# A change to a kernel

A Trainium2 kernel in raw Bass. Each change is traced through the code before it is run; then its result is given, and at the end why.

## The inputs

From the reference program:

~~~python
kernel_name = 'mk_gps_d1_gnn_r8_b3ac43'
~~~

The reference program's inputs, by name, type and shape:

~~~text
x: float32 [6250, 256]
src: int32 [100000]
dst: int32 [100000]
edge_weight: float32 [100000]
L0_gnn_Ws: float32 [4, 256, 64]
L0_gnn_bs: float32 [4, 64]
L0_gnn_aw: float32 [4, 129]
L0_gnn_ab: float32 [4]
L0_mix_ln1_w: float32 [256]
L0_mix_ln1_b: float32 [256]
L0_mix_Wx: float32 [256, 256]
L0_mix_bx: float32 [256]
L0_mix_Wq: float32 [32, 32]
L0_mix_Wk: float32 [32, 32]
L0_mix_Wv: float32 [32, 32]
L0_mix_Wo: float32 [256, 256]
L0_mix_bo: float32 [256]
L0_mix_ln2_w: float32 [256]
L0_mix_ln2_b: float32 [256]
L0_mix_W1: float32 [1024, 256]
L0_mix_b1: float32 [1024]
L0_mix_W2: float32 [256, 1024]
L0_mix_b2: float32 [256]
L0_ffn_Wg: float32 [256, 8]
L0_ffn_bg: float32 [8]
L0_ffn_W1: float32 [8, 256, 512]
L0_ffn_b1: float32 [8, 512]
L0_ffn_W2: float32 [8, 512, 256]
L0_ffn_b2: float32 [8, 256]
~~~

## The kernel

This version passes the check below. Parts that the changes do not touch are left out, as marked.

~~~python
from contextlib import ExitStack
import concourse.bass as bass
from concourse import mybir
F32 = mybir.dt.float32
I32 = mybir.dt.int32
BF16 = mybir.dt.bfloat16
ALU = mybir.AluOpType
ACT = mybir.ActivationFunctionType
AX = mybir.AxisListType.X
ds = bass.ds
P = 128
N = 6250
D = 256
T = -(-N // P)
LAST = N - (T - 1) * P
J = 7
G = T // J
GN = J * P
HALF = GN // 2
KC = D // P
GH, GO = 4, 64
FW = D + GH
FX = FW + GH
MH, MD = 8, 32
HID = 1024
# ... lines 26 to 31 stand in the diff
CB = 40
SC = CB // 2
NB = EC // CB
B = 8
CU = 2
UNIT = CU * P
UG = B // CU
CH = -(-(ECOUNT // UNIT + T) // (2 * UG)) * 2 * B
CI = CH // (2 * B)
CPP = CH // B
EPS = 1e-5
NEG = -1e30
assert T == G * J and NB * CB == EC and NB > G
def wait(eng, sem, count):
    eng.wait_ge(sem, count)
    if not isinstance(count, int):
        eng.nop(nofuse=True)
def norm_stats(nc, dve, act_go, act_done, count, src, st, mv, var, sd, r, nb):
    for j in range(J):
        nc.vector.bn_stats(st[:, j, :], src(j))
    dve.drain()
    for j in range(J):
        nc.vector.bn_aggr(mv[:, j, :], st[:, j, :])
    dve.drain()
    nc.vector.tensor_scalar(var[:, :], mv[:, :, 1], EPS, None, ALU.add).then_inc(act_go, 1)
    wait(dve, act_done, count)
    nc.vector.reciprocal(r[:, :], sd[:, :])
    dve.drain()
    return nc.vector.scalar_tensor_tensor(nb[:, :], mv[:, :, 0], -1.0, r[:, :], ALU.mult, ALU.mult)
def constants(nc, ctx, sb, sem):
    k = {}
    k["X"] = sb(ctx, "X", [P, T, D])
    k["scl"] = sb(ctx, "scl", [P, T, 4])
    k["a_src"] = sb(ctx, "a_src", [P, T, 3, GH], BF16)
    k["ident"] = sb(ctx, "ident", [P, P])
    k["ones"] = sb(ctx, "ones", [P, P])
    k["iota"] = sb(ctx, "iota", [P, P])
    k["awe"] = sb(ctx, "awe", [P, GH])
    k["tiles"] = sb(ctx, "tiles", [1, CH // CU + 4 * UG], I32)
    return k
def front(nc, k, d, dram, sb, ps, sem, keep):
    ctx = ExitStack()
    with ctx:
        X, scl, a_src, ident, ones, iota = (k[n] for n in ("X", "scl", "a_src", "ident", "ones", "iota"))
        order = sb(keep, "order", [EP, EC], I32)
# ... lines 77 to 82 left out
        k.update(order=order, rec=rec, tile_f=tile_f, carry=carry, kmax=kmax, stage_i=stage_i, stage_r=stage_r)
        k["E"] = E = sb(keep, "E", [EP, T, CB])
        k["S"] = S = sb(keep, "S", [EP, T, CB])
        k["seg"] = seg = sb(keep, "seg", [EP, T, CB], mybir.dt.bfloat16)
        k["pos"] = sb(keep, "pos", [EP, CB])
# ... lines 88 to 95 left out
        before = sb(ctx, "before", [P, P])
# ... lines 97 to 120 left out
        st = sb(ctx, "st", [P, J, 6])
        mv = sb(ctx, "mv", [P, J, 2])
        var = sb(ctx, "var", [P, J])
        sd = sb(ctx, "sd", [P, J])
        r = sb(ctx, "r", [P, 2, J])
        nb = sb(ctx, "nb", [P, 2, J])
# ... lines 127 to 137 left out
        pt = [ps(ctx, f"f_pt{i}", [P, 512]) for i in range(2)]
# ... lines 139 to 141 left out
        pb = ps(ctx, "f_pb", [P, 512])
        x_in, edges_in, weights_in = sem("x_in"), sem("edges_in"), sem("weights_in")
        consts_made, blocks_made, x_cleared = sem("consts_made"), sem("blocks_made"), sem("x_cleared")
        hist_done, counts_done, bases_done = sem("hist_done"), sem("counts_done"), sem("bases_done")
        sorted_ = k["sorted"] = sem("sorted_")
        scattered = k["scattered"] = [sem("scattered0"), sem("scattered1")]
        staged = k["staged"] = sem("staged")
        blank_made, blank_out = sem("blank_made"), sem("blank_out")
        ctile_made, ctile_out, tiles_in = sem("ctile_made"), sem("ctile_out"), sem("tiles_in")
        bias_made, folded, fold_kept = sem("bias_made"), sem("folded"), sem("fold_kept")
        var_go, sd_done, stats_go, xn_done, z_done = (sem(s) for s in ("var_go", "sd_done", "stats_go", "xn_done", "z_done"))
        turned, turned_kept, fe_prod, fe_kept = (sem(s) for s in ("turned", "turned_kept", "fe_prod", "fe_kept"))
        qk_prod, qk_kept, qsub, qexp, rows_ready = (sem(s) for s in ("qk_prod", "qk_kept", "qsub", "qexp", "rows_ready"))
        rows_out, rows_free = sem("rows_out"), sem("rows_free")
        k["rows_out"] = rows_out
        block = ctx.enter_context(nc.Block())
# ... lines 158 to 167 left out
            sp.dma_start(k["tiles"][0:1, UG:UG + CH // CU], dram["ctile"].unsqueeze(0)).then_inc(tiles_in, 16)
# ... lines 169 to 312 left out
            nc.vector.memset(k["tiles"][0:1, 0:UG], 0)
            nc.vector.memset(k["tiles"][0:1, UG + CH // CU:], 0)
# ... lines 315 to 413 left out
    E, S, seg, carry, tile_f, pos, pos_i, eq0 = (k[n] for n in ("E", "S", "seg", "carry", "tile_f", "pos", "pos_i", "eq0"))
# ... lines 415 to 438 left out
    nc.vector.scalar_tensor_tensor(out=k["order"][:, ds(b * CB, CB)], in0=pos_i[:, 1, :], scalar=float(CH),
                                   in1=pos_i[:, 2, :], op0=ALU.mult, op1=ALU.add).then_inc(k["sorted"], 1)
def scatter(nc, pool, k, dram, b, first):
    wait(pool, k["sorted"], b + 1)
    for slot in range(2):
# ... lines 444 to 453 left out
    ctx = ExitStack()
    with ctx:
        X, scl, ident, ones, iota, kmax = (k[n] for n in ("X", "scl", "ident", "ones", "iota", "kmax"))
        w1 = sb(ctx, "w1", [P, KC, HID])
        w2 = sb(ctx, "w2", [P, HC, D])
# ... lines 459 to 464 left out
        rows = sb(ctx, "m_rows", [P, 4, D])
# ... lines 466 to 468 left out
        st = sb(ctx, "m_st", [P, J, 6])
        mv = sb(ctx, "m_mv", [P, J, 2])
        var = sb(ctx, "m_var", [P, J])
        sd = sb(ctx, "m_sd", [P, J])
        r = sb(ctx, "m_r", [P, J])
        nb = sb(ctx, "m_nb", [P, J])
# ... lines 475 to 481 left out
        gT = sb(ctx, "gT", [P, HC, GN])
# ... lines 483 to 485 left out
        pt = [ps(ctx, f"m_pt{i}", [P, 512]) for i in range(2)]
        p1 = [ps(ctx, f"m_p1{i}", [P, 512]) for i in range(2)]
        p2 = [ps(ctx, f"m_p2{i}", [P, 512]) for i in range(2)]
# ... lines 489 to 493 left out
        block = ctx.enter_context(nc.Block())
# ... lines 495 to 507 left out
                sp.dma_start(tile[:, :, :], d[name].rearrange("(k p) n -> p k n", p=P)).then_inc(s["w_in"], 16)
# ... lines 509 to 526 left out
        def _(pool):
            with pool.Fori(G, NB) as b:
                scatter(nc, pool, k, dram, b, False)
            for slot in range(2):
                pool.wait_ge(k["scattered"][slot], NB * 16 * SC)
# ... lines 532 to 617 left out
            pe.sem_inc(s["g_made"], 2)
# ... lines 619 to 735 left out
def graph(nc, k, d, dram, sb, ps, sem):
    ctx = ExitStack()
    with ctx:
        X, a_src, ident, iota, awe = (k[n] for n in ("X", "a_src", "ident", "iota", "awe"))
        erec = sb(ctx, "erec", [P, CH + 2 * B, 4])
        acc = sb(ctx, "acc", [P, T, FW])
        hot = sb(ctx, "hot", [P, 2, B, P])
        hotT = sb(ctx, "hotT", [P, 2, B, P], BF16)
        rows = sb(ctx, "g_rows", [P, 2, B, FW])
# ... lines 745 to 758 left out
        block = ctx.enter_context(nc.Block())
        @block.sync
        def _(sp):
            sp.dma_start(erec[:, 0:CH, :], dram["rec"].rearrange("(p c) f -> p c f", p=P)).then_inc(s["rec_in"], 16)
            sp.wait_ge(s["rec_in"], 16)
        @block.gpsimd
        def _(pool):
            nc.gpsimd.memset(pad_i[:, :], 0.0).then_inc(s["pad_made"], 1)
            pool.wait_ge(s["pad_made"], 1)
            nc.gpsimd.affine_select(out=pad_i[:, :], in_=pad_i[:, :], compare_op=ALU.is_gt, fill=1.0,
                                    base=LAST, pattern=[[0, 1]], channel_multiplier=-1).then_inc(s["pad_made"], 1)
            pool.wait_ge(s["rec_in"], 16)
            pool.sem_inc(s["scaled"], 2)
            with pool.Fori(0, CI) as i:
                for u in range(2):
                    q = i * 2 + u
                    wait(pool, s["scaled"], q + 1)
                    nc.gpsimd.tensor_copy(gi[:, u, :], erec[:, ds(q * B, B), 0]).then_inc(s["idx_made"], 1)
                    wait(pool, s["idx_made"], q + 1)
                    for b in range(B):
                        nc.gpsimd.indirect_dma_start(rows[:, u, b, :], None, dram["feat"],
                                                     bass.IndirectOffsetOnAxis(gi[:, u, b:b + 1], 0))\
                            .then_inc(gathered[u], 16)
        @block.scalar
        def _(act):
            def keep_turned(q, u):
                wait(act, s["hot_turned"], q + 1)
                for n in range(2):
                    last = nc.scalar.copy(hotT[:, u, 4 * n:4 * n + 4, :].rearrange("p b e -> p (b e)"), pT[n][:, :])
                last.then_inc(s["hotT_kept"], 1)
            keep_turned(0, 0)
            with act.Fori(0, CI) as i:
                nc.scalar.activation(warm[:, 1:2], warm[:, 0:1], ACT.Exp)
                for u in range(2):
                    q = i * 2 + u
                    wait(act, s["sc_made"], q + 1)
                    nc.scalar.activation(wrows[:, u, :, D:FW], sc[:, u, :, :], ACT.Exp).then_inc(s["w_made"], 1)
                    keep_turned(q + 1, 1 - u)
        @block.tensor
        def _(pe):
            def turn(q, u):
# ... lines 800 to 812 left out
            def load_tiles(c0, n):
                _, regs = nc.values_load_multi_w_load_instructions(
                    k["tiles"][0:1, ds(c0, n)], engines=[pe.engine], min_val=0, max_val=T - 1,
                    skip_runtime_bounds_check_because="the tile numbers are clipped where the table is made")
                return regs
            pe.sem_inc(s["hotT_kept"], 1)
            pe.sem_inc(s["pre_made"], 2)
# ... lines 820 to 824 left out
            with pe.Fori(0, CI) as i:
                tiles = load_tiles(i * 2 * UG + 2 * UG, 2 * UG)
# ... lines 827 to 840 left out
        def _(dve):
            def make_hot(q, u):
                nc.vector.tensor_tensor(hot[:, u, :, :], iota[:, :].unsqueeze(1).broadcast_to([P, B, P]),
                                        erec[:, ds(q * B, B), 1].unsqueeze(2).broadcast_to([P, B, P]),
                                        ALU.is_equal).then_inc(s["hot_made"], 1)
# ... lines 846 to 855 left out
            def add_sums(q, tiles):
                for n in range(UG):
                    at = acc[:, ds(tiles[n], 1), :].rearrange("p a f -> p (a f)")
# ... lines 859 to 861 left out
                    nc.vector.tensor_tensor(at, at, pO[n][:, 0:FW], ALU.add).then_inc(s["acc_done"], 1)
# ... lines 863 to 875 left out
            def load_tiles(c0, n):
                _, regs = nc.values_load_multi_w_load_instructions(
                    k["tiles"][0:1, ds(c0, n)], engines=[dve.engine], min_val=0, max_val=T - 1,
                    skip_runtime_bounds_check_because="the tile numbers are clipped where the table is made")
                return regs
            with dve.Fori(0, CI) as i:
                tiles = load_tiles(i * 2 * UG, 2 * UG)
                for u in range(2):
# ... lines 884 to 894 left out
                    nc.vector.tensor_tensor(wrows[:, u, :, 0:D].rearrange("p b (h o) -> p b h o", o=GO),
                                            rows[:, u, :, 0:D].rearrange("p b (h o) -> p b h o", o=GO),
                                            wrows[:, u, :, D:FW].unsqueeze(3).broadcast_to([P, B, GH, GO]),
                                            ALU.mult).then_inc(s["scaled"], 1)
                    add_sums(q - 1, tiles[u * UG:(u + 1) * UG])
# ... lines 900 to 903 left out
            for g in range(G):
                t0 = g * J
                nc.vector.reciprocal(inv[:, :, :], acc[:, t0:t0 + J, D:FW])
                dve.drain()
                a4 = acc[:, t0:t0 + J, 0:D].rearrange("p j (h o) -> p j h o", o=GO)
                nc.vector.tensor_tensor(a4, a4, inv[:, :, :].unsqueeze(3).broadcast_to([P, J, GH, GO]), ALU.mult)
                dve.drain()
                nc.vector.tensor_tensor(X[:, t0:t0 + J, :], X[:, t0:t0 + J, :], acc[:, t0:t0 + J, 0:D], ALU.add)
# ... lines 912 to 1055 stand in the diff
                nc.vector.tensor_reduce(m1[:, :], eq[:, :, :], AX, ALU.max)
# ... lines 1057 to 1108 stand in the diff
        def sb(stack, name, shape, dt=F32):
            return stack.enter_context(nc.sbuf_tensor(name, shape, dt))
        def ps(stack, name, shape):
            return stack.enter_context(nc.psum_tensor(name, shape, F32))
        def sem(name):
            return ctx.enter_context(nc.semaphore(name))
        k = constants(nc, ctx, sb, sem)
        with ExitStack() as keep:
            front(nc, k, d, dram, sb, ps, sem, keep)
            mixer(nc, k, d, dram, sb, ps, sem)
        graph(nc, k, d, dram, sb, ps, sem)
        experts(nc, k, d, dram, sb, ps, sem)
def kernel(x, src, dst, edge_weight, L0_gnn_Ws, L0_gnn_bs, L0_gnn_aw, L0_gnn_ab, L0_mix_ln1_w, L0_mix_ln1_b,
           L0_mix_Wx, L0_mix_bx, L0_mix_Wq, L0_mix_Wk, L0_mix_Wv, L0_mix_Wo, L0_mix_bo, L0_mix_ln2_w, L0_mix_ln2_b,
           L0_mix_W1, L0_mix_b1, L0_mix_W2, L0_mix_b2, L0_ffn_Wg, L0_ffn_bg, L0_ffn_W1, L0_ffn_b1, L0_ffn_W2,
           L0_ffn_b2):
# ... lines 1125 to 1127 left out
    def a(v):
        return np.ascontiguousarray(np.asarray(v))
    def flip(v):
        return np.ascontiguousarray(np.asarray(v).T)
    def column(v):
        v = np.asarray(v)
        return a(np.moveaxis(v.reshape(v.shape[:-1] + (-1, P)), -1, 0))
    gws, gaw = np.asarray(L0_gnn_Ws), np.asarray(L0_gnn_aw)
    arrays = {
        "x": a(x), "src": a(src), "dst": a(dst), "edge_weight": a(edge_weight),
        "Ws": a(gws.transpose(1, 0, 2).reshape(D, GH * GO)), "WsT": a(gws.transpose(0, 2, 1).reshape(GH * GO, D)),
# ... lines 1139 to 1152 stand in the diff
         for n, v in arrays.items()}
    out = nc.dram_tensor("out_rows", (N, D), F32, kind="ExternalOutput").ap()
    build(nc, d, out)
    r = run(nc, [{f"in_{n}": v for n, v in arrays.items()}], core_ids=[0])
    return r.results[0]["out_rows"]
~~~

## The check

Each version is built for the chip and then run in the instruction-level simulator with its race detector on. The run must end, and the outputs must be finite and agree with the reference within bounds. A version can fail by a data race, a semaphore race, a deadlock, NaN or inf, wrong values, a read of memory that it has not written, or a refusal by the build. The simulator fills memory that was never written with NaN and refuses most reads of bytes that still belong to an earlier tile.

## Change 1, to the kernel above

~~~diff
--- before.py
+++ after.py
@@ -26,6 +26,15 @@
 HC = HID // P
 NE, EH, TOP = 8, 512, 2
 EHC = EH // P
+CAP = (T + 1) * P
+IDLE = NE * CAP
+NOWHERE = IDLE + P
+CT = (TOP * N + NE * (P - 1)) // P
+TU = 8
+ZS = 4
+TURNS = (CT - 1) // TU
+TABLE = CT + ZS - 1
+assert TURNS * TU == CT - 1 and TU % ZS == 0 and G % 2 == 1
 ECOUNT = 100000
 EP = 125
 EC = ECOUNT // EP
@@ -912,144 +921,204 @@
 def experts(nc, k, d, dram, sb, ps, sem):
     ctx = ExitStack()
     with ctx:
-        X, ident = k["X"], k["ident"]
-        w1 = sb(ctx, "e_w1", [P, NE, KC, EH])
-        w2 = sb(ctx, "e_w2", [P, NE, EHC, D])
+        hots = sb(ctx, "hots", [P, TOP, T, NE])
+        pos = sb(ctx, "pos_z", [P, TOP, T])
+        y_at = sb(ctx, "y_at", [P, TOP, T], I32)
+        tile_row = sb(ctx, "tile_row", [1, TABLE], I32)
+        tile_exp = sb(ctx, "tile_exp", [1, TABLE], I32)
+        with ExitStack() as wctx:
+            w = {"w1": sb(wctx, "e_w1", [P, NE, KC, EH]), "w2": sb(wctx, "e_w2", [P, NE, EHC, D]),
+                 "b1": sb(wctx, "e_b1", [P, NE, EH]), "b2": sb(wctx, "e_b2", [P, NE, D])}
+            route(nc, k, d, dram, sb, ps, sem, w, hots, pos, y_at, tile_row, tile_exp)
+            run_tiles(nc, k, dram, sb, ps, sem, w, tile_row, tile_exp)
+        combine(nc, k, dram, sb, sem, y_at)
+def route(nc, k, d, dram, sb, ps, sem, w, hots, pos, y_at, tile_row, tile_exp):
+    ctx = ExitStack()
+    with ctx:
+        X, ident, ones = k["X"], k["ident"], k["ones"]
         wg = sb(ctx, "wg", [P, KC, NE])
         bg = sb(ctx, "bg", [P, NE])
-        b1 = sb(ctx, "e_b1", [P, NE, EHC])
-        b2 = sb(ctx, "e_b2", [NE, D])
-        st = sb(ctx, "e_st", [P, J, 6])
-        mv = sb(ctx, "e_mv", [P, J, 2])
-        var = sb(ctx, "e_var", [P, J])
-        sd = sb(ctx, "e_sd", [P, J])
-        r = sb(ctx, "e_r", [P, J])
-        nb = sb(ctx, "e_nb", [P, J])
-        z = sb(ctx, "e_z", [P, J, D])
-        zT = sb(ctx, "e_zT", [P, KC, GN])
-        gT = sb(ctx, "e_gT", [P, EHC, GN])
+        st = sb(ctx, "e_st", [P, T, 6])
+        mv = sb(ctx, "e_mv", [P, T, 2])
+        var = sb(ctx, "e_var", [P, T])
+        sd = sb(ctx, "e_sd", [P, T])
+        r = sb(ctx, "e_r", [P, T])
+        nb = sb(ctx, "e_nb", [P, T])
+        z = sb(ctx, "e_z", [P, 2, J, D])
+        zT = sb(ctx, "e_zT", [P, J, D])
         gate = sb(ctx, "gate", [P, J, NE])
         rank_i = sb(ctx, "rank_i", [P, NE], I32)
         rank = sb(ctx, "rank", [P, NE])
         m1 = sb(ctx, "m1", [P, J])
         eq = sb(ctx, "eq", [P, J, NE])
-        hot1 = sb(ctx, "hot1", [P, J, NE])
-        mask = sb(ctx, "mask", [P, J, NE])
-        maskT = sb(ctx, "maskT", [NE, GN])
-        Y = sb(ctx, "Y", [P, J, D])
+        mask = sb(ctx, "mask", [P, J + 1, NE])
+        before = sb(ctx, "e_before", [P, P])
+        region_i = sb(ctx, "region_i", [P, NE], I32)
+        region = sb(ctx, "region", [P, NE])
+        base = sb(ctx, "base", [P, NE])
+        base_i = sb(ctx, "base_i", [P, NE], I32)
+        away_i = sb(ctx, "away_i", [P, 1], I32)
+        away = sb(ctx, "away", [P, 2])
+        valid = sb(ctx, "valid", [P, 1])
+        place = sb(ctx, "place", [P, J, NE])
+        chosen = sb(ctx, "chosen", [P, TOP, J, NE])
+        picked = sb(ctx, "picked", [P, TOP, J])
+        z_at = sb(ctx, "z_at", [P, 2, TOP, J], I32)
+        none = sb(ctx, "none", [P, D])
+        tiles_i = sb(ctx, "tiles_i", [P, NE], I32)
+        tiles = sb(ctx, "tiles_e", [P, NE])
+        tend = sb(ctx, "tend", [P, NE])
+        delta = sb(ctx, "delta", [P, NE])
+        step = sb(ctx, "step", [P, NE])
+        moved = sb(ctx, "moved", [P, TOP, T])
+        onesE = sb(ctx, "onesE", [P, NE])
+        tnum_i = sb(ctx, "tnum_i", [1, TABLE], I32)
+        tnum = sb(ctx, "tnum", [1, TABLE])
+        full = sb(ctx, "full", [1, TABLE, NE])
+        texp = sb(ctx, "texp", [1, TABLE])
+        trow = sb(ctx, "trow", [1, TABLE])
         pt = [ps(ctx, f"e_pt{i}", [P, 512]) for i in range(2)]
-        pg = ps(ctx, "e_pg", [P, 512])
-        pb = ps(ctx, "e_pb", [P, 512])
-        p1 = [ps(ctx, f"e_p1{i}", [P, 512]) for i in range(2)]
-        p2 = [ps(ctx, f"e_p2{i}", [P, 512]) for i in range(2)]
-        s = {n: sem("e_" + n) for n in ("w_in rank_made var_go sd_done stats z_made z_turned zT_kept gate_prod "
-                                        "mask_made mask_turned maskT_kept b_prod y_started h_prod g_made y_prod "
-                                        "y_kept out_made out_done out_free").split()}
+        pg = [ps(ctx, f"e_pg{i}", [P, 512]) for i in range(2)]
+        pr = ps(ctx, "e_pr", [P, 512])
+        s = {n: sem("e_" + n) for n in ("w_in gate_in consts var_go sd_done stats z_made z_turned zT_kept gate_prod "
+                                        "mask_made rank_prod sent_free at_made none_made base_made filled").split()}
+        sent = [sem("e_sent0"), sem("e_sent1")]
         block = ctx.enter_context(nc.Block())
         @block.sync
         def _(sp):
-            sp.dma_start(wg[:, :, :], d["Wg"].rearrange("(k p) n -> p k n", p=P)).then_inc(s["w_in"], 16)
-            sp.dma_start(bg[:, :], d["bg"].partition_broadcast(P)).then_inc(s["w_in"], 16)
-            sp.dma_start(b1[:, :, :], d["eb1_c"]).then_inc(s["w_in"], 16)
-            sp.dma_start(b2[:, :], d["eb2"]).then_inc(s["w_in"], 16)
+            sp.dma_start(wg[:, :, :], d["Wg"].rearrange("(k p) n -> p k n", p=P)).then_inc(s["gate_in"], 16)
+            sp.dma_start(bg[:, :], d["bg"].partition_broadcast(P)).then_inc(s["gate_in"], 16)
             for e in range(NE):
-                sp.dma_start(w1[:, e, :, :], d["eW1"][e].rearrange("(k p) n -> p k n", p=P)).then_inc(s["w_in"], 16)
-                sp.dma_start(w2[:, e, :, :], d["eW2"][e].rearrange("(k p) n -> p k n", p=P)).then_inc(s["w_in"], 16)
-            with sp.Fori(0, G - 1) as g:
-                wait(sp, s["out_made"], g + 1)
-                sp.dma_start(dram["out"][ds(g * GN, GN), :].rearrange("(j p) c -> p j c", p=P), Y[:, :, :])\
-                    .then_inc(s["out_done"], 16)
-                wait(sp, s["out_done"], g * 16 + 16)
-                sp.sem_inc(s["out_free"], 1)
-            sp.wait_ge(s["out_made"], G)
-            n0 = (G - 1) * GN
-            sp.dma_start(dram["out"][n0:n0 + (J - 1) * P, :].rearrange("(j p) c -> p j c", p=P),
-                         Y[:, 0:J - 1, :]).then_inc(s["out_done"], 16)
-            sp.dma_start(dram["out"][n0 + (J - 1) * P:N, :], Y[0:LAST, J - 1, :]).then_inc(s["out_done"], 16)
-            sp.wait_ge(s["out_done"], 16 * (G + 1))
+                sp.dma_start(w["w1"][:, e, :, :], d["eW1"][e].rearrange("(k p) n -> p k n", p=P)).then_inc(s["w_in"], 16)
+                sp.dma_start(w["w2"][:, e, :, :], d["eW2"][e].rearrange("(k p) n -> p k n", p=P)).then_inc(s["w_in"], 16)
+            sp.dma_start(w["b1"][:, :, :], d["eb1"].partition_broadcast(P)).then_inc(s["w_in"], 16)
+            sp.dma_start(w["b2"][:, :, :], d["eb2"].partition_broadcast(P)).then_inc(s["w_in"], 16)
+            sp.wait_ge(s["none_made"], 1)
+            sp.dma_start(dram["z"][IDLE:IDLE + P, :], none[:, :]).then_inc(s["filled"], 16)
+            sp.wait_ge(s["base_made"], 1)
+            _, ends = nc.values_load_multi_w_load_instructions(
+                base_i[0:1, :], engines=[sp.engine], min_val=0, max_val=IDLE - P,
+                skip_runtime_bounds_check_because="an expert's region is longer than the number of nodes")
+            sp.wait_ge(s["sent_free"], G + 2)
+            for e in range(NE):
+                sp.dma_start(dram["z"][ds(ends[e], P), :], none[:, :]).then_inc(s["filled"], 16)
+            sp.wait_ge(s["filled"], 16 * (NE + 1))
+            sp.wait_ge(s["w_in"], 16 * (2 * NE + 2))
         @block.gpsimd
         def _(pool):
-            nc.gpsimd.iota(rank_i[:, :], pattern=[[-1, NE]], base=NE, channel_multiplier=0).then_inc(s["rank_made"], 1)
+            nc.gpsimd.iota(rank_i[:, :], pattern=[[-1, NE]], base=NE, channel_multiplier=0).then_inc(s["consts"], 1)
+            nc.gpsimd.iota(region_i[:, :], pattern=[[CAP, NE]], base=0, channel_multiplier=0).then_inc(s["consts"], 1)
+            nc.gpsimd.iota(away_i[:, :], pattern=[[0, 1]], base=NOWHERE, channel_multiplier=1).then_inc(s["consts"], 1)
+            nc.gpsimd.iota(tnum_i[:, :], pattern=[[1, TABLE]], base=0, channel_multiplier=0).then_inc(s["consts"], 1)
+            nc.gpsimd.memset(before[:, :], 1.0).then_inc(s["consts"], 1)
+            nc.gpsimd.memset(valid[:, :], 1.0).then_inc(s["consts"], 1)
+            pool.wait_ge(s["consts"], 6)
+            nc.gpsimd.affine_select(out=before[:, :], in_=before[:, :], compare_op=ALU.is_gt, fill=0.0,
+                                    base=0, pattern=[[1, P]], channel_multiplier=-1).then_inc(s["consts"], 1)
+            nc.gpsimd.affine_select(out=valid[:, :], in_=valid[:, :], compare_op=ALU.is_gt, fill=0.0,
+                                    base=LAST, pattern=[[0, 1]], channel_multiplier=-1).then_inc(s["consts"], 1)
+            pool.sem_inc(s["sent_free"], 2)
+            def send(g, u):
+                wait(pool, s["at_made"], g + 1)
+                for j in range(J):
+                    for n in range(TOP):
+                        nc.gpsimd.indirect_dma_start(dram["z"], bass.IndirectOffsetOnAxis(z_at[:, u, n, j:j + 1], 0),
+                                                     z[:, u, j, :], None).then_inc(sent[u], 16)
+            with pool.Fori(0, G // 2) as i:
+                for u in range(2):
+                    send(i * 2 + u, u)
+                    wait(pool, sent[u], i * (16 * TOP * J) + 16 * TOP * J)
+                    pool.sem_inc(s["sent_free"], 1)
+            send(G - 1, 0)
+            pool.wait_ge(sent[0], (G // 2 + 1) * 16 * TOP * J)
+            pool.sem_inc(s["sent_free"], 1)
         @block.scalar
         def _(act):
-            act.wait_ge(s["w_in"], 16 * NWALL)
-            with act.Fori(0, G) as g:
-                wait(act, s["var_go"], g + 1)
-                nc.scalar.activation(sd[:, :], var[:, :], ACT.Sqrt).then_inc(s["sd_done"], 1)
-                wait(act, s["stats"], g + 1)
-                for j in range(J):
-                    nc.scalar.activation(z[:, j, :], X[:, ds(g * J + j, 1), :].rearrange("p a c -> p (a c)"),
-                                         ACT.Identity, bias=nb[:, j:j + 1], scale=r[:, j:j + 1]).then_inc(s["z_made"], 1)
+            act.wait_ge(s["var_go"], 1)
+            nc.scalar.activation(sd[:, :], var[:, :], ACT.Sqrt).then_inc(s["sd_done"], 1)
+            act.wait_ge(s["stats"], 1)
+            def norm(g, u):
+                wait(act, s["sent_free"], g + 1)
+                for j in range(J):
+                    nc.scalar.activation(z[:, u, j, :], X[:, ds(g * J + j, 1), :].rearrange("p a c -> p (a c)"),
+                                         ACT.Identity, bias=nb[:, ds(g * J + j, 1)], scale=r[:, ds(g * J + j, 1)])\
+                        .then_inc(s["z_made"], 1)
                 for j in range(J):
                     wait(act, s["z_turned"], g * J + j + 1)
-                    nc.scalar.copy(zT[:, :, j * P:(j + 1) * P], pt[j % 2][:, 0:D].rearrange("p (k c) -> p k c", k=KC))\
-                        .then_inc(s["zT_kept"], 1)
-                for e in range(NE):
-                    for n in range(2 * EHC):
-                        hc, half = n // 2, n % 2
-                        wait(act, s["h_prod"], g * (2 * EHC * NE) + e * 2 * EHC + n + 1)
-                        if n == 0:
-                            wait(act, s["y_prod"], g * (J * NE) + e * J + 1)
-                        nc.scalar.activation(gT[:, hc, half * HALF:(half + 1) * HALF], p1[half][:, 0:HALF], ACT.Gelu,
-                                             bias=b1[:, e, hc:hc + 1]).then_inc(s["g_made"], 1)
+                    nc.scalar.copy(zT[:, j, :], pt[j % 2][:, 0:D]).then_inc(s["zT_kept"], 1)
+            with act.Fori(0, G // 2) as i:
+                for u in range(2):
+                    norm(i * 2 + u, u)
+            norm(G - 1, 0)
         @block.tensor
         def _(pe):
-            pe.wait_ge(s["w_in"], 16 * NWALL)
-            pe.sem_inc(s["zT_kept"], 1)
-            pe.sem_inc(s["g_made"], 2)
-            pe.sem_inc(s["y_kept"], 1)
-            pe.sem_inc(s["y_started"], 1)
-            pe.sem_inc(s["y_prod"], 1)
-            with pe.Fori(0, G) as g:
-                wait(pe, s["z_made"], g * J + J)
-                for j in range(J):
-                    wait(pe, s["zT_kept"], g * J + max(j - 1, 0) + 1)
+            def gates(g, u):
+                for j in range(J):
+                    wait(pe, s["z_made"], g * J + j + 1)
+                    wait(pe, s["zT_kept"], g * J + j + 1)
                     for c in range(KC):
-                        last = nc.tensor.transpose(pt[j % 2][:, c * P:(c + 1) * P], z[:, j, c * P:(c + 1) * P], ident[:, :])
+                        last = nc.tensor.transpose(pt[j % 2][:, c * P:(c + 1) * P], z[:, u, j, c * P:(c + 1) * P],
+                                                   ident[:, :])
                     last.then_inc(s["z_turned"], 1)
-                wait(pe, s["zT_kept"], g * J + J + 1)
+                wait(pe, s["zT_kept"], g * J + J + 2)
                 for j in range(J):
                     for c in range(KC):
-                        last = nc.tensor.matmul(pg[:, j * NE:(j + 1) * NE], zT[:, c, j * P:(j + 1) * P], wg[:, c, :],
+                        last = nc.tensor.matmul(pg[u][:, j * NE:(j + 1) * NE], zT[:, j, c * P:(c + 1) * P], wg[:, c, :],
                                                 start=(c == 0), stop=(c == KC - 1))
                 last.then_inc(s["gate_prod"], 1)
-                for e in range(NE):
-                    if e == 1:
-                        wait(pe, s["mask_made"], g + 1)
-                        for j in range(J):
-                            last = nc.tensor.transpose(pt[j // 4][0:NE, j % 4 * P:(j % 4 + 1) * P], mask[:, j, :], ident[:, :])
-                        last.then_inc(s["mask_turned"], 1)
-                    for n in range(2 * EHC):
-                        hc, half = n // 2, n % 2
-                        wait(pe, s["g_made"], g * (2 * EHC * NE) + e * 2 * EHC + n + 1)
-                        for c in range(KC):
-                            last = nc.tensor.matmul(p1[half][:, 0:HALF], w1[:, e, c, hc * P:(hc + 1) * P],
-                                                    zT[:, c, half * HALF:(half + 1) * HALF],
-                                                    start=(c == 0), stop=(c == KC - 1))
-                        last.then_inc(s["h_prod"], 1)
-                    wait(pe, s["g_made"], g * (2 * EHC * NE) + (e + 1) * 2 * EHC + 2)
-                    for j in range(J):
-                        wait(pe, s["y_kept"], g * (J * NE) + e * J + max(j - 1, 0) + 1)
-                        for hc in range(EHC):
-                            last = nc.tensor.matmul(p2[j % 2][:, 0:D], gT[:, hc, j * P:(j + 1) * P], w2[:, e, hc, :],
-                                                    start=(hc == 0), stop=(hc == EHC - 1))
-                        last.then_inc(s["y_prod"], 1)
-                wait(pe, s["maskT_kept"], g + 1)
-                for j in range(J):
-                    wait(pe, s["y_started"], g * J + j + 1)
-                    nc.tensor.matmul(pb[:, 0:D], maskT[:, j * P:(j + 1) * P], b2[:, :], start=True, stop=True)\
-                        .then_inc(s["b_prod"], 1)
+            def ranks(g):
+                wait(pe, s["mask_made"], g + 1)
+                nc.tensor.matmul(pr[:, 0:(J + 1) * NE], before[:, :], mask[:, :, :].rearrange("p j e -> p (j e)"),
+                                 start=True, stop=False)
+                for j in range(J):
+                    last = nc.tensor.matmul(pr[:, (j + 1) * NE:(J + 1) * NE], ones[:, :],
+                                            mask[:, j:j + 1, :].broadcast_to([P, J - j, NE]),
+                                            start=False, stop=(j == J - 1))
+                last.then_inc(s["rank_prod"], 1)
+            pe.wait_ge(s["consts"], 8)
+            pe.wait_ge(s["gate_in"], 32)
+            pe.sem_inc(s["zT_kept"], 2)
+            gates(0, 0)
+            with pe.Fori(0, G // 2) as i:
+                for u in range(2):
+                    gates(i * 2 + u + 1, 1 - u)
+                    ranks(i * 2 + u)
+            ranks(G - 1)
         @block.vector
         def _(dve):
-            dve.wait_ge(s["w_in"], 16 * NWALL)
-            dve.wait_ge(s["rank_made"], 1)
+            nc.vector.memset(none[:, :], 0.0).then_inc(s["none_made"], 1)
+            nc.vector.memset(mask[:, J, :], 0.0)
+            nc.vector.memset(onesE[:, :], 1.0)
+            with dve.Fori(0, G) as g:
+                for j in range(J):
+                    nc.vector.bn_stats(st[:, ds(g * J + j, 1), :].rearrange("p a c -> p (a c)"),
+                                       X[:, ds(g * J + j, 1), :].rearrange("p a c -> p (a c)"))
+            dve.drain()
+            for t in range(T):
+                nc.vector.bn_aggr(mv[:, t, :], st[:, t, :])
+            dve.drain()
+            nc.vector.tensor_scalar(var[:, :], mv[:, :, 1], EPS, None, ALU.add).then_inc(s["var_go"], 1)
+            dve.wait_ge(s["sd_done"], 1)
+            nc.vector.reciprocal(r[:, :], sd[:, :])
+            dve.drain()
+            nc.vector.scalar_tensor_tensor(nb[:, :], mv[:, :, 0], -1.0, r[:, :], ALU.mult, ALU.mult)\
+                .then_inc(s["stats"], 1)
+            dve.wait_ge(s["consts"], 8)
+            dve.wait_ge(s["gate_in"], 32)
             nc.vector.tensor_copy(rank[:, :], rank_i[:, :])
+            nc.vector.tensor_copy(region[:, :], region_i[:, :])
+            nc.vector.tensor_copy(away[:, 0:1], away_i[:, :])
+            nc.vector.tensor_copy(tnum[:, :], tnum_i[:, :])
+            dve.drain()
+            nc.vector.tensor_scalar(away[:, 1:2], away[:, 0:1], -1.0, None, ALU.mult)
+            nc.vector.tensor_copy(base[:, :], region[:, :])
             dve.drain()
             rank3 = rank[:, :].unsqueeze(1).broadcast_to([P, J, NE])
-            def pick_top(values, hot):
-                nc.vector.tensor_reduce(m1[:, :], values, AX, ALU.max)
-                dve.drain()
-                nc.vector.tensor_tensor(eq[:, :, :], values, m1[:, :].unsqueeze(2).broadcast_to([P, J, NE]), ALU.is_equal)
+            def pick_top(hot):
+                nc.vector.tensor_reduce(m1[:, :], gate[:, :, :], AX, ALU.max)
+                dve.drain()
+                nc.vector.tensor_tensor(eq[:, :, :], gate[:, :, :], m1[:, :].unsqueeze(2).broadcast_to([P, J, NE]),
+                                        ALU.is_equal)
                 dve.drain()
                 nc.vector.tensor_tensor(eq[:, :, :], eq[:, :, :], rank3, ALU.mult)
                 dve.drain()
@@ -1057,52 +1126,272 @@
                 dve.drain()
                 nc.vector.tensor_tensor(hot, m1[:, :].unsqueeze(2).broadcast_to([P, J, NE]), rank3, ALU.is_equal)
                 dve.drain()
-            dve.sem_inc(s["out_free"], 1)
-            with dve.Fori(0, G) as g:
-                norm_stats(nc, dve, s["var_go"], s["sd_done"], g + 1,
-                           lambda j: X[:, ds(g * J + j, 1), :].rearrange("p a c -> p (a c)"),
-                           st, mv, var, sd, r, nb).then_inc(s["stats"], 1)
+            def pick(g, u, last):
+                t0 = g * J
+                hot = [hots[:, n, ds(t0, J), :] for n in range(TOP)]
                 wait(dve, s["gate_prod"], g + 1)
-                nc.vector.tensor_tensor(gate[:, :, :], pg[:, 0:J * NE].rearrange("p (j e) -> p j e", e=NE),
+                nc.vector.tensor_tensor(gate[:, :, :], pg[u][:, 0:J * NE].rearrange("p (j e) -> p j e", e=NE),
                                         bg[:, :].unsqueeze(1).broadcast_to([P, J, NE]), ALU.add)
                 dve.drain()
-                pick_top(gate[:, :, :], hot1[:, :, :])
-                nc.vector.scalar_tensor_tensor(out=gate[:, :, :], in0=hot1[:, :, :], scalar=-3e38, in1=gate[:, :, :],
+                pick_top(hot[0])
+                nc.vector.scalar_tensor_tensor(out=gate[:, :, :], in0=hot[0], scalar=-3e38, in1=gate[:, :, :],
                                                op0=ALU.mult, op1=ALU.add)
                 dve.drain()
-                pick_top(gate[:, :, :], mask[:, :, :])
-                nc.vector.tensor_tensor(mask[:, :, :], mask[:, :, :], hot1[:, :, :], ALU.add).then_inc(s["mask_made"], 1)
-                wait(dve, s["out_free"], g + 1)
-                dve.drain()
-                for e in range(NE):
-                    for j in range(J):
-                        wait(dve, s["y_prod"], g * (J * NE) + e * J + j + 2)
-                        if e == 0:
-                            nc.vector.tensor_scalar(Y[:, j, :], p2[j % 2][:, 0:D], mask[:, j, e:e + 1], None, ALU.mult)\
-                                .then_inc(s["y_kept"], 1)
-                        else:
-                            nc.vector.scalar_tensor_tensor(out=Y[:, j, :], in0=p2[j % 2][:, 0:D], scalar=mask[:, j, e:e + 1],
-                                                           in1=Y[:, j, :], op0=ALU.mult, op1=ALU.add)\
-                                .then_inc(s["y_kept"], 1)
+                pick_top(hot[1])
+                if last:
+                    nc.vector.tensor_scalar(hots[:, :, T - 1, :], hots[:, :, T - 1, :], valid[:, :], None, ALU.mult)
                     dve.drain()
-                    if e == 1:
-                        wait(dve, s["mask_turned"], g + 1)
-                        nc.vector.tensor_copy(maskT[:, 0:4 * P], pt[0][0:NE, 0:4 * P])
-                        nc.vector.tensor_copy(maskT[:, 4 * P:GN], pt[1][0:NE, 0:3 * P]).then_inc(s["maskT_kept"], 1)
-                nc.vector.tensor_tensor(Y[:, :, :], Y[:, :, :], X[:, ds(g * J, J), :], ALU.add)
-                dve.drain()
-                for j in range(J):
-                    wait(dve, s["b_prod"], g * J + j + 1)
-                    nc.vector.tensor_tensor(Y[:, j, :], Y[:, j, :], pb[:, 0:D], ALU.add).then_inc(s["y_started"], 1)
-                wait(dve, s["y_started"], g * J + J + 1)
-                dve.sem_inc(s["out_made"], 1)
-NWALL = 4 + 2 * NE
+                nc.vector.tensor_tensor(mask[:, 0:J, :], hot[0], hot[1], ALU.add).then_inc(s["mask_made"], 1)
+                both = hots[:, :, ds(t0, J), :]
+                nc.vector.tensor_reduce(picked[:, :, :], both, AX, ALU.add)
+                dve.drain()
+                nc.vector.tensor_scalar(picked[:, :, :], picked[:, :, :], away[:, 1:2], away[:, 0:1], ALU.mult, ALU.add)
+                wait(dve, s["rank_prod"], g + 1)
+                nc.vector.tensor_tensor(place[:, :, :], pr[:, 0:J * NE].rearrange("p (j e) -> p j e", e=NE),
+                                        base[:, :].unsqueeze(1).broadcast_to([P, J, NE]), ALU.add)
+                dve.drain()
+                nc.vector.tensor_tensor(base[:, :], base[:, :], pr[:, J * NE:(J + 1) * NE], ALU.add)
+                nc.vector.tensor_tensor(chosen[:, :, :, :], both,
+                                        place[:, :, :].unsqueeze(1).broadcast_to([P, TOP, J, NE]), ALU.mult)
+                dve.drain()
+                nc.vector.tensor_reduce(pos[:, :, ds(t0, J)], chosen[:, :, :, :], AX, ALU.add)
+                dve.drain()
+                nc.vector.tensor_tensor(pos[:, :, ds(t0, J)], pos[:, :, ds(t0, J)], picked[:, :, :], ALU.add)
+                dve.drain()
+                wait(dve, s["sent_free"], g + 1)
+                nc.vector.tensor_copy(z_at[:, u, :, :], pos[:, :, ds(t0, J)]).then_inc(s["at_made"], 1)
+            with dve.Fori(0, G // 2) as i:
+                for u in range(2):
+                    pick(i * 2 + u, u, False)
+            pick(G - 1, 0, True)
+            dve.drain()
+            nc.vector.tensor_copy(base_i[:, :], base[:, :]).then_inc(s["base_made"], 1)
+            nc.vector.tensor_tensor(tiles[:, :], base[:, :], region[:, :], ALU.subtract)
+            dve.drain()
+            nc.vector.tensor_scalar(tiles_i[:, :], tiles[:, :], float(P - 1), None, ALU.add)
+            dve.drain()
+            nc.vector.tensor_scalar(tiles_i[:, :], tiles_i[:, :], P.bit_length() - 1, None, ALU.logical_shift_right)
+            dve.drain()
+            nc.vector.tensor_copy(tiles[:, :], tiles_i[:, :])
+            dve.drain()
+            nc.vector.tensor_tensor_scan(tend[:, :], onesE[:, :], tiles[:, :], 0.0, ALU.mult, ALU.add)
+            nc.vector.tensor_scalar(step[:, :], tiles[:, :], -float(P), float(CAP), ALU.mult, ALU.add)
+            dve.drain()
+            nc.vector.tensor_tensor(delta[:, :], tend[:, :], tiles[:, :], ALU.subtract)
+            nc.vector.tensor_tensor(full[:, :, :], tend[0:1, :].unsqueeze(1).broadcast_to([1, TABLE, NE]),
+                                    tnum[:, :].unsqueeze(2).broadcast_to([1, TABLE, NE]), ALU.is_le)
+            dve.drain()
+            nc.vector.scalar_tensor_tensor(out=delta[:, :], in0=delta[:, :], scalar=float(P), in1=region[:, :],
+                                           op0=ALU.mult, op1=ALU.subtract)
+            nc.vector.tensor_reduce(texp[:, :], full[:, :, :], AX, ALU.add)
+            dve.drain()
+            nc.vector.tensor_scalar(tile_exp[:, :], texp[:, :], float(NE - 1), None, ALU.min)
+            nc.vector.tensor_tensor(full[:, :, :], full[:, :, :], step[0:1, :].unsqueeze(1).broadcast_to([1, TABLE, NE]),
+                                    ALU.mult)
+            dve.drain()
+            nc.vector.tensor_reduce(trow[:, :], full[:, :, :], AX, ALU.add)
+            dve.drain()
+            nc.vector.scalar_tensor_tensor(out=trow[:, :], in0=tnum[:, :], scalar=float(P), in1=trow[:, :],
+                                           op0=ALU.mult, op1=ALU.add)
+            dve.drain()
+            nc.vector.tensor_scalar(tile_row[:, :], trow[:, :], float(IDLE), None, ALU.min)
+            for n in range(TOP):
+                nc.vector.tensor_tensor(hots[:, n, :, :], hots[:, n, :, :],
+                                        delta[:, :].unsqueeze(1).broadcast_to([P, T, NE]), ALU.mult)
+            dve.drain()
+            nc.vector.tensor_reduce(moved[:, :, :], hots[:, :, :, :], AX, ALU.add)
+            dve.drain()
+            nc.vector.tensor_tensor(pos[:, :, :], pos[:, :, :], moved[:, :, :], ALU.add)
+            dve.drain()
+            nc.vector.tensor_scalar(y_at[:, :, :], pos[:, :, :], float(CT * P - 1), None, ALU.min)
+def run_tiles(nc, k, dram, sb, ps, sem, w, tile_row, tile_exp):
+    ctx = ExitStack()
+    with ctx:
+        ident = k["ident"]
+        zt = sb(ctx, "t_z", [P, ZS, D])
+        zT = sb(ctx, "t_zT", [P, 2, D])
+        h = sb(ctx, "t_h", [P, 2, EH])
+        gl = sb(ctx, "t_g", [P, 2, EH])
+        gT = sb(ctx, "t_gT", [P, 2, EH])
+        y = sb(ctx, "t_y", [P, ZS, D])
+        pz = [ps(ctx, f"t_pz{i}", [P, 512]) for i in range(2)]
+        pg = ps(ctx, "t_pg", [P, 512])
+        p1 = [ps(ctx, f"t_p1{i}", [P, 512]) for i in range(2)]
+        p2 = [ps(ctx, f"t_p2{i}", [P, 512]) for i in range(2)]
+        s = {n: sem("t_" + n) for n in ("z_turned zT_kept h_prod h_made g_made g_turned gT_kept y_prod y_made "
+                                        "y_out y_free").split()}
+        z_in = [sem(f"t_z_in{i}") for i in range(ZS)]
+        block = ctx.enter_context(nc.Block())
+        def load(eng, table, at, n, top):
+            _, regs = nc.values_load_multi_w_load_instructions(
+                table[0:1, ds(at, n)], engines=[eng.engine], min_val=0, max_val=top,
+                skip_runtime_bounds_check_because="the entries are clipped where the table is made")
+            return regs
+        @block.sync
+        def _(sp):
+            rows = load(sp, tile_row, 0, ZS, IDLE)
+            for t in range(ZS):
+                sp.dma_start(zt[:, t, :], dram["z"][ds(rows[t], P), :]).then_inc(z_in[t], 16)
+            with sp.Fori(0, TURNS) as i:
+                rows = load(sp, tile_row, i * TU + ZS, TU, IDLE)
+                for v in range(TU):
+                    t = i * TU + v + 1
+                    wait(sp, s["z_turned"], t)
+                    sp.dma_start(zt[:, v % ZS, :], dram["z"][ds(rows[v], P), :]).then_inc(z_in[v % ZS], 16)
+            for n in range(ZS):
+                sp.wait_ge(z_in[n], 16 * (TURNS * TU // ZS + 1))
+        @block.gpsimd
+        def _(pool):
+            pool.sem_inc(s["y_free"], ZS)
+            def store(t, slot):
+                wait(pool, s["y_made"], t + 3)
+                pool.dma_start(dram["y"][ds(t * P, P), :], y[:, slot, :]).then_inc(s["y_out"], 16)
+                wait(pool, s["y_out"], t * 16 + 16)
+                pool.sem_inc(s["y_free"], 1)
+            with pool.Fori(0, CT // ZS) as i:
+                for v in range(ZS):
+                    store(i * ZS + v, v)
+            for v in range(CT % ZS):
+                store(CT // ZS * ZS + v, v)
+        @block.scalar
+        def _(act):
+            def keep_rows(t, slot):
+                wait(act, s["z_turned"], t + 1)
+                nc.scalar.copy(zT[:, slot, :], pz[slot][:, 0:D]).then_inc(s["zT_kept"], 1)
+            def keep_hidden(t, slot):
+                wait(act, s["g_turned"], t + 1)
+                nc.scalar.copy(gT[:, slot, :], pg[:, :]).then_inc(s["gT_kept"], 1)
+            def gelu(t, slot):
+                wait(act, s["h_made"], t + 1)
+                nc.scalar.activation(gl[:, slot, :], h[:, slot, :], ACT.Gelu).then_inc(s["g_made"], 1)
+            keep_rows(0, 0)
+            keep_rows(1, 1)
+            gelu(0, 0)
+            with act.Fori(0, TURNS) as i:
+                for v in range(TU):
+                    t, u = i * TU + v + 1, (v + 1) % 2
+                    keep_rows(t + 1, 1 - u)
+                    keep_hidden(t - 1, 1 - u)
+                    gelu(t, u)
+            keep_hidden(CT - 1, (CT - 1) % 2)
+        @block.tensor
+        def _(pe):
+            def turn_rows(t, slot, used, u):
+                wait(pe, z_in[slot], used * 16 + 16)
+                for c in range(KC):
+                    last = nc.tensor.transpose(pz[u][:, c * P:(c + 1) * P], zt[:, slot, c * P:(c + 1) * P], ident[:, :])
+                last.then_inc(s["z_turned"], 1)
+            def turn_hidden(t, u):
+                wait(pe, s["g_made"], t + 1)
+                for c in range(EHC):
+                    last = nc.tensor.transpose(pg[:, c * P:(c + 1) * P], gl[:, u, c * P:(c + 1) * P], ident[:, :])
+                last.then_inc(s["g_turned"], 1)
+            def first(t, e, u):
+                wait(pe, s["zT_kept"], t + 1)
+                for c in range(KC):
+                    last = nc.tensor.matmul(p1[u][:, :], zT[:, u, c * P:(c + 1) * P],
+                                            w["w1"][:, ds(e, 1), c, :].rearrange("p a n -> p (a n)"),
+                                            start=(c == 0), stop=(c == KC - 1))
+                last.then_inc(s["h_prod"], 1)
+            def second(t, e, u):
+                wait(pe, s["gT_kept"], t + 1)
+                wait(pe, s["y_made"], t + 1)
+                for c in range(EHC):
+                    last = nc.tensor.matmul(p2[u][:, 0:D], gT[:, u, c * P:(c + 1) * P],
+                                            w["w2"][:, ds(e, 1), c, :].rearrange("p a n -> p (a n)"),
+                                            start=(c == 0), stop=(c == EHC - 1))
+                last.then_inc(s["y_prod"], 1)
+            pe.sem_inc(s["y_made"], 2)
+            turn_rows(0, 0, 0, 0)
+            turn_rows(1, 1, 0, 1)
+            first(0, load(pe, tile_exp, 0, 1, NE - 1)[0], 0)
+            with pe.Fori(0, TURNS) as i:
+                exp = load(pe, tile_exp, i * TU, TU + 1, NE - 1)
+                for v in range(TU):
+                    t, u = i * TU + v + 1, (v + 1) % 2
+                    turn_rows(t + 1, (v + 2) % ZS, i * (TU // ZS) + (v + 2) // ZS, 1 - u)
+                    turn_hidden(t - 1, 1 - u)
+                    first(t, exp[v + 1], u)
+                    second(t - 1, exp[v], 1 - u)
+            turn_hidden(CT - 1, (CT - 1) % 2)
+            second(CT - 1, load(pe, tile_exp, CT - 1, 1, NE - 1)[0], (CT - 1) % 2)
+        @block.vector
+        def _(dve):
+            def hidden(t, e, u):
+                wait(dve, s["h_prod"], t + 1)
+                nc.vector.tensor_tensor(h[:, u, :], p1[u][:, :], w["b1"][:, ds(e, 1), :].rearrange("p a n -> p (a n)"),
+                                        ALU.add).then_inc(s["h_made"], 1)
+            def result(t, e, u, slot):
+                wait(dve, s["y_prod"], t + 1)
+                wait(dve, s["y_free"], t + 1)
+                nc.vector.tensor_tensor(y[:, slot, :], p2[u][:, 0:D], w["b2"][:, ds(e, 1), :].rearrange("p a n -> p (a n)"),
+                                        ALU.add).then_inc(s["y_made"], 1)
+            hidden(0, load(dve, tile_exp, 0, 1, NE - 1)[0], 0)
+            with dve.Fori(0, TURNS) as i:
+                exp = load(dve, tile_exp, i * TU, TU + 1, NE - 1)
+                for v in range(TU):
+                    t, u = i * TU + v + 1, (v + 1) % 2
+                    hidden(t, exp[v + 1], u)
+                    result(t - 1, exp[v], 1 - u, v % ZS)
+            result(CT - 1, load(dve, tile_exp, CT - 1, 1, NE - 1)[0], (CT - 1) % 2, (CT - 1) % ZS)
+def combine(nc, k, dram, sb, sem, y_at):
+    ctx = ExitStack()
+    with ctx:
+        X = k["X"]
+        at = sb(ctx, "c_at", [P, 2, TOP, J], I32)
+        got = sb(ctx, "c_got", [P, 2, TOP, J, D])
+        at_made, summed, added, out_done = sem("c_at_made"), sem("c_summed"), sem("c_added"), sem("c_out_done")
+        fetched = [sem("c_fetched0"), sem("c_fetched1")]
+        block = ctx.enter_context(nc.Block())
+        @block.sync
+        def _(sp):
+            with sp.Fori(0, G - 1) as g:
+                wait(sp, added, g + 1)
+                sp.dma_start(dram["out"][ds(g * GN, GN), :].rearrange("(j p) c -> p j c", p=P), X[:, ds(g * J, J), :])\
+                    .then_inc(out_done, 16)
+            sp.wait_ge(added, G)
+            sp.dma_start(dram["out"][(G - 1) * GN:(T - 1) * P, :].rearrange("(j p) c -> p j c", p=P),
+                         X[:, T - J:T - 1, :]).then_inc(out_done, 16)
+            sp.dma_start(dram["out"][(T - 1) * P:N, :], X[0:LAST, T - 1, :]).then_inc(out_done, 16)
+            sp.wait_ge(out_done, 16 * (G + 1))
+        @block.gpsimd
+        def _(pool):
+            def fetch(g, u):
+                wait(pool, summed, g + 1)
+                nc.gpsimd.tensor_copy(at[:, u, :, :], y_at[:, :, ds(g * J, J)]).then_inc(at_made, 1)
+                wait(pool, at_made, g + 1)
+                for j in range(J):
+                    for n in range(TOP):
+                        nc.gpsimd.indirect_dma_start(got[:, u, n, j, :], None, dram["y"],
+                                                     bass.IndirectOffsetOnAxis(at[:, u, n, j:j + 1], 0))\
+                            .then_inc(fetched[u], 16)
+            pool.sem_inc(summed, 2)
+            with pool.Fori(0, G // 2) as i:
+                for u in range(2):
+                    fetch(i * 2 + u, u)
+            fetch(G - 1, 0)
+        @block.vector
+        def _(dve):
+            def add(g, u, turn):
+                wait(dve, fetched[u], turn * (16 * TOP * J) + 16 * TOP * J)
+                nc.vector.tensor_tensor(got[:, u, 0, :, :], got[:, u, 0, :, :], got[:, u, 1, :, :], ALU.add)
+                dve.drain()
+                nc.vector.tensor_tensor(X[:, ds(g * J, J), :], X[:, ds(g * J, J), :], got[:, u, 0, :, :], ALU.add)\
+                    .then_inc(added, 1)
+                dve.drain()
+                dve.sem_inc(summed, 1)
+            with dve.Fori(0, G // 2) as i:
+                for u in range(2):
+                    add(i * 2 + u, u, i)
+            add(G - 1, 0, G // 2)
 def build(nc, d, out):
     dram = {
         "feat": nc.dram_tensor("feat", (T * P, FW), F32, kind="Internal").ap(),
         "qk": nc.dram_tensor("qk_rows", (T * P, 2 * D), F32, kind="Internal").ap(),
         "rec": nc.dram_tensor("edge_records", (P * CH, 4), F32, kind="Internal").ap(),
         "ctile": nc.dram_tensor("unit_tiles", (CH // CU,), I32, kind="Internal").ap(),
+        "z": nc.dram_tensor("expert_rows", (NOWHERE + P, D), F32, kind="Internal").ap(),
+        "y": nc.dram_tensor("expert_results", (CT * P, D), F32, kind="Internal").ap(),
         "out": out,
     }
     with ExitStack() as ctx:
@@ -1139,14 +1428,14 @@
         "bs": a(np.asarray(L0_gnn_bs).reshape(GH * GO)),
         "bs_c": column(np.asarray(L0_gnn_bs).reshape(GH * GO)), "bx_c": column(L0_mix_bx),
         "ln1_wc": column(L0_mix_ln1_w), "ln1_bc": column(L0_mix_ln1_b), "ln2_wc": column(L0_mix_ln2_w),
-        "ln2_bc": column(L0_mix_ln2_b), "b1_c": column(L0_mix_b1), "eb1_c": column(L0_ffn_b1),
+        "ln2_bc": column(L0_mix_ln2_b), "b1_c": column(L0_mix_b1),
         "aw": a(gaw), "awe": a(gaw[:, 2 * GO]), "ab": a(L0_gnn_ab),
         "ln1_w": a(L0_mix_ln1_w), "ln1_b": a(L0_mix_ln1_b), "Wx": a(L0_mix_Wx), "WxT": flip(L0_mix_Wx),
         "WqT": flip(L0_mix_Wq), "WkT": flip(L0_mix_Wk), "WvT": flip(L0_mix_Wv),
         "WoT": flip(L0_mix_Wo), "bo": a(L0_mix_bo),
         "W1T": flip(L0_mix_W1), "W2T": flip(L0_mix_W2), "b2": a(L0_mix_b2),
         "Wg": a(L0_ffn_Wg), "bg": a(L0_ffn_bg), "eW1": a(L0_ffn_W1), "eW2": a(L0_ffn_W2),
-        "eb2": a(L0_ffn_b2),
+        "eb1": a(L0_ffn_b1), "eb2": a(L0_ffn_b2),
     }
     nc = bacc.Bacc("TRN2", target_bir_lowering=False, num_devices=1)
     d = {n: nc.dram_tensor(f"in_{n}", v.shape, mybir.dt.from_np(v.dtype), kind="ExternalInput").ap()
~~~

### Trace

1. Hunks in order.
 - Constants: CAP=50·128=6400, IDLE=51200, NOWHERE=51328, CT=13516//128=105, TU=8, ZS=4, TURNS=13, TABLE=108. 13·8=104=CT−1 and G=7 is odd, so the assert holds.
 - `experts` splits into three. `route` does norm, gate, rank, scatter to DRAM `z` and tables; it uses 5 PSUM banks. `run_tiles` does 105 expert tiles; it uses 7 banks. `combine` gathers DRAM `y`, adds to X and stores.
 - `build` adds `z` (51456 rows) and `y` (13440 rows).
 - `eb1` replaces `eb1_c`.

2. Space. X 50176, weights 90112, other constants about 5.4 KB, persistent tables 4784 and route buffers about 33 KB come to about 184 KB, against roughly 208 KiB usable. `run_tiles` needs 22.5 KB in place of the 33. `combine` runs after `wctx` closes. There is ample room.

3. Statistics and constants. `consts` reaches 8 only after both `affine_select`s, which follow `wait_ge(consts, 6)`. `before[k,m]` keeps 1 where m−k>0, giving an exclusive rank. `valid` keeps p<106=LAST. DVE fills st for 49 tiles, drains, aggregates, drains, then does var, sd, r and nb with a drain before nb. `gate_in` is waited at its full 32 before PE or DVE reads wg or bg.

4. Gate pipeline. `zT_kept` starts at 2.
 - For g=0: j=0 waits 1, j=2 waits 3 (one keep, freeing pt[0]), j=6 waits 7.
 - Before the gate matmul PE waits gJ+J+2, meaning all seven are kept. So the odd-J clash, j=6 then j=0 both in pt[0], is closed by `wait(pe, s["zT_kept"], g * J + J + 2)`.
 - Overwriting zT in the next group needs a later `z_turned`, from a transpose issued after the gate matmuls. The Trainium skill's tensor engine page states that matmuls complete in program order.

5. Can gates(g+1) ahead of ranks(g) deadlock? `sent_free` starts at 2, so norm(0) and norm(1) pass. norm(2) needs 3, which is send(0) complete, which needs pick(0), which needs ranks(0). PE issues ranks(0) before gates(2), so there is no cycle. At the end `sent_free` is 2+6+1=9=G+2, which SP awaits. z[u] and z_at[u] are rewritten only after send(g−2) is complete.

6. PSUM in ranks. The first matmul has start=True over 64 columns; the ones-matmuls with start=False add mask j into blocks j+1..7. Block 7 starts from the zeroed `mask[:, J, :]` and ends as group totals. pr is rewritten only after `mask_made` for the next group, which DVE posts after its reads and drains. pg[u] is rewritten after ranks(g) has waited for `mask_made`, posted after DVE read pg[u]. The out slice is 2-D and the broadcast rhs 3-D; element counts agree (7·8=56 for j=0).

7. Positions. pos = e·6400+rank for real nodes, since picked = 1·(−away)+away = 0. For the 22 invalid partitions of tile 48 it is away = 51328+p, at most 51455, inside 51456 rows. All values are under 2^24 and exact. Can a tile read unwritten z? Expert e has n rows plus 128 zero rows at ends[e], covering ceil(n/128)·128. 6250+128=6378<6400, and the largest end 51050 is at most IDLE−P=51072. Idle tiles read the filled IDLE rows.

8. Do any two scatters hit the same row? Within one DMA the rows are distinct. For the last group, j=6, the n=0 and n=1 DMAs both name rows NOWHERE+106..127 for invalid partitions, and nothing waits between them: `.then_inc(sent[u], 16)` is waited only after all 14. The Trainium skill's DMA page says that two DMAs on the same queue are not ordered in their writes. The bytes are identical and those rows are never read, so no value can differ. Whether the detector follows computed DRAM rows of indirect writes is not shown. This stays as a possible B.

9. Tables. tiles=(n+127)>>7; tend is the inclusive scan; texp counts tend≤t. trow=128t+Σ(6400−128·tiles) over finished experts, which is e·6400+128·(t−start). Past the end it is ≥51200 and is clipped. delta=128·start−e·6400 moves pos to the y row; invalid ones clip to 13439, a row written by tile 104. Each dependent pair has a drain between, including the read of `full` before its multiply.

10. `run_tiles` loads. SP loads tiles 0..3; turn i, v waits z_turned ≥ t=8i+v+1, so tile t−1 is turned, then refills slot v%4=(t−1)%4 with tile t+3. The last index is 107 <108. Each slot is filled 27 times, matching 16·27 at the end. PE's use count 2i+(v+2)//4 equals (t+1)//4.

11. `run_tiles` handoffs.
 - t=1: turn_rows(2) writes pz[0] after first(0) waited zT_kept≥1. turn_hidden(0) needs gelu(0), which ACT issued before its loop. first(1) uses fresh p1[1]. second(0) needs gT_kept≥1 and y_made≥1 (starts at 2).
 - t=50: first(50) reuses p1[0]; PE has waited g_made≥50, which implies hidden(48) is done. hidden(50) overwrites h[0] after gelu(48), by the same chain. second(49) needs y_made≥50, hence result(47) has left p2[1].
 - t=104: turn_rows(105) reads a loaded idle tile. keep_hidden(104) and second(104) follow the loops; exp spans entries 96..104.
 - The single bank pg is rewritten after PE's gT_kept wait in the previous second().

12. y. y_free starts at 4; result(t−1) waits t, so tile t−5 is stored. `store` waits y_made ≥ t+3, which is 2 seeds plus t+1 results, and waits out its own DMA. 26·4+1=105 stores fill all rows of y. The PE seed precedes every DVE increment through y_prod.

13. `combine`. fetch(g) waits summed≥g+1 from a seed of 2, so add(g−2) is finished before got[u] and at[u] are reused. fetched waits 224 per turn on separate semaphores; u=0 ends at 4·224. SP stores 6 groups and two tails: 8·16=16(G+1). Rows 5376..6143 come from X tiles 42..47, the tail from 106 partitions of tile 48.

14. Removed waits and values. The old w_in wait is replaced by gate_in in route and by SP's `wait_ge(s["w_in"], 288)` before its block ends. The old mask was 0/1, and b1, b2 and the residual X are each added once, so the sum is the same.

15. Weighing. No certain fault was found. The riskiest access for ordering is the z slot refill, closed by `wait(sp, s["z_turned"], t)`. The residual risk is the same-row scatter of step 8, harmless in value but unordered, and after it a builder objection to the 3-D broadcast operand. A pass is the forecast.

Verdict before the run: it passes the check (chance of passing: 66 in 100).

### Result

The version failed with a data race.

~~~text
RaceCondition: Single-core race (core 0)
WRITE(expert_rows) without proper synchronization with prior op WRITE(expert_rows) that updates e_sent0 to 880, but this WRITE only waited on e_sent0 >= 672. Both are SDMA packets (numbered per (queue, engine) ring, over the whole run, in the order their producers registered them): prior is packet #1777 on SWDGE queue 0 (qPoolDynamic) engine 10; current is packet #1778 on SWDGE queue 0 (qPoolDynamic) engine 10: same ring (engine 10), but no packet from #1777 up to (not including) #1778 carries DMB or WB, and a bit on the later packet itself orders nothing before it. Remedy: DMB or WB on the ea [cut]
Prior Instruction I-3465 :  PL DMACopy out=[dt.float32@expert_rows_set:[[256, 51456], [1, 256]]] in=[dt.float32@e_z_set+1536:[[3584, 128], [1, 256]], dt.int32@z_at_set+6:[[28, 128], [1, 1]], R[Pool_last_index_3463]] queue=qPoolDynamic mode=Copy oob_is_err=True cce_op=AluOpType.bypass single_packet=False ant_dge_precooked=False  update:S[e_sent0]+=16
Current Instruction I-3468 :  PL DMACopy out=[dt.float32@expert_rows_set:[[256, 51456], [1, 256]]] in=[dt.float32@e_z_set+1536:[[3584, 128], [1, 256]], dt.int32@z_at_set+13:[[28, 128], [1, 1]], R[Pool_last_index_3466]] queue=qPoolDynamic mode=Copy oob_is_err=True cce_op=AluOpType.bypass single_packet=False ant_dge_precooked=False  update:S[e_sent0]+=16
~~~

## Trying a fix

Step 8 found this fault. The prior instruction's `z_at_set+6` is n=0, j=6 and posts 880 = 672 + 13·16; the current one's `+13` is n=1, j=6, issued after waiting only 672. Both write rows NOWHERE+106..127. The remedy text is cut.

~~~diff
--- before.py
+++ after.py
@@ -1023,4 +1023,6 @@
                 for j in range(J):
                     for n in range(TOP):
+                        if isinstance(g, int) and j == J - 1 and n > 0:
+                            pool.wait_ge(sent[u], g // 2 * (16 * TOP * J) + 16 * (TOP * j + n))
                         nc.gpsimd.indirect_dma_start(dram["z"], bass.IndirectOffsetOnAxis(z_at[:, u, n, j:j + 1], 0),
                                                      z[:, u, j, :], None).then_inc(sent[u], 16)
~~~

Only `send(G - 1, 0)` has a plain integer g, so one wait is added: 3·224 + 16·13 = 880. Only thirteen finished DMAs of that group can reach it, so the n=0 write lands before the n=1 write is issued. The final 896 stays reachable and no space is used. Elsewhere scatter rows are distinct. The main risk is a second fault in `run_tiles` or `combine`, which the stopped run had not reached. Chance of passing: 82 in 100.

The patched version passed the check.

The pass confirms that the wait for 880 closes the reported overlap, and no second fault showed in `run_tiles` or `combine`; the patched version was not run on a chip. The patch cures the fault for the check. It gives up one overlap: the last scatter of the last group waits for all thirteen before it, though only the thirteenth shares its rows. No other place needs mending.

## Why change 1 failed

The deciding rule is in the message and in the Trainium skill's DMA page: a shared ring does not order two writes, and a wait for the full completion count does. Before the change these lines did not exist: `experts` scattered nothing and stored `Y` by direct DMAs to distinct rows. A chip (not run) would not be harmed: both writes carry the same bytes from `z[:, 0, 6, :]`, and tiles read no row above `IDLE + 127` = 51327.

On a chip. Only the checker objects to this; by the code and the pages no harm to the result on a chip follows (not run).

The trace in hindsight. Step 8 found the exact pair, including "nothing waits between them". It then kept it only as a possible failure because "no value can differ" and because detector coverage of indirect writes "is not shown".

The check names a data race as a failure of its own, so equal bytes settle only the chip's result, not the verdict. On every schedule the two DMAs name the same rows, and no wait orders them, so "No certain fault was found" in step 15 is false.

Step 15 repeated the mistake by calling this a "residual risk" and naming the z slot refill as the riskiest access. The refill is ordered by `wait(sp, s["z_turned"], t)`; the scatter had no line that ordered it. The patched version supplies one, a wait on `sent[u]` before the second scatter to the shared rows. The other counts rechecked here (27 fills per slot, the end 51050, `sent_free` 9) hold. Step 3 lists `sd` among the results of DVE; ScalarE makes it, by `nc.scalar.activation(sd[:, :], var[:, :], ACT.Sqrt)`, which does not bear on the verdict.

To carry over. When a scatter sends unwanted rows to a dump area, check that two DMAs in flight never name the same dump row: under a race check an unordered overlap fails even if the bytes are equal and never read.
